# A change to a kernel

A Trainium2 kernel in raw Bass. Each change is traced through the code before it is run; then its result is given, and at the end why.

## The inputs

The reference program's inputs, by name, type and shape:

~~~text
x: float32 [3125, 64]
src: int32 [100000]
dst: int32 [100000]
edge_attr_32: float32 [100000, 32]
edge_attr_64: float32 [100000, 64]
L0_gnn_W1: float32 [5, 64, 128]
L0_gnn_b1: float32 [5, 128]
L0_gnn_W2: float32 [5, 128, 64]
L0_gnn_b2: float32 [5, 64]
L0_gnn_We1: float32 [5, 32, 64]
L0_gnn_be1: float32 [5, 64]
L0_gnn_We2: float32 [5, 64, 64]
L0_gnn_be2: float32 [5, 64]
L0_gnn_res_w: float32 [5]
L0_gnn_dot_scale: float32 [5]
L0_gnn_ln_g: float32 [5, 64]
L0_gnn_ln_b: float32 [5, 64]
L1_gnn_weight: float32 [64, 64]
L1_gnn_bias: float32 [64]
L2_gnn_l1_wq: float32 [64, 128]
L2_gnn_l1_bq: float32 [128]
L2_gnn_l1_wk: float32 [64, 128]
L2_gnn_l1_bk: float32 [128]
L2_gnn_l1_wv: float32 [64, 128]
L2_gnn_l1_bv: float32 [128]
L2_gnn_l1_ws: float32 [64, 64]
L2_gnn_l1_bs: float32 [64]
L2_gnn_l2_wq: float32 [64, 128]
L2_gnn_l2_bq: float32 [128]
L2_gnn_l2_wk: float32 [64, 128]
L2_gnn_l2_bk: float32 [128]
L2_gnn_l2_wv: float32 [64, 128]
L2_gnn_l2_bv: float32 [128]
L2_gnn_l2_ws: float32 [64, 64]
L2_gnn_l2_bs: float32 [64]
~~~

## The kernel

This version passes the check below. Parts that the changes do not touch are left out, as marked.

~~~python
from contextlib import ExitStack
import concourse.bass as bass
from concourse import mybir
ALU = mybir.AluOpType
ACT = mybir.ActivationFunctionType
F32 = mybir.dt.float32
BF16 = mybir.dt.bfloat16
I32 = mybir.dt.int32
# ... lines 9 to 14 stand in the diff
D = 64
E = 100000
DA = 32
LAYERS = 5
HEADS = 2
W = -(-N // P)
NP = W * P
TAIL = N - (W - 1) * P
EP = 125
ET = E // EP
GT = 8
QUAD = 4
TILES = -(-((E + W * W * (P - 1)) // P + W * (QUAD - 1)) // 32) * 32
NG = TILES // GT
U = 4
TRIPS = NG // U
IDS = D + LAYERS * D
ROW = IDS + 2
# ... lines 33 to 38 left out
JB = 4
IB = ET // JB
CC = 20
NCHUNK = IB // CC
CS = 8
SR = 4
QT = IB // CS
# ... lines 46 to 53 left out
G_LAG, S_LAG = 1, 5
RING = 4
PAIRS = NG + 8
# ... lines 57 to 59 left out
NQ = TILES // QUAD
# ... lines 61 to 64 left out
    def __init__(self, eng, sem, base=0):
        self.eng, self.sem, self.base, self.n = eng, sem, base, 0
# ... lines 67 to 70 left out
def graph_kernel(nc, x_in, src_in, dst_in, a32_in, a64_in, w1_in, b1_in, w2_in, b2_in, we1_in, be1_in,
                 we2_in, be2_in, resw_in, dots_in, lng_in, lnb_in, gw_in, gb_in, conv_in, out):
    with ExitStack() as ctx:
        def sb(name, shape, dt=F32):
            return ctx.enter_context(nc.sbuf_tensor(name, shape, dt))
        def sem(name):
            return ctx.enter_context(nc.semaphore(name))
        def dram(name, shape, dt=F32):
            return nc.dram_tensor(name, shape, dt, kind="Internal").ap()
# ... lines 80 to 86 stand in the diff
        iotap = sb("iotap", [P, 1])
        ident = sb("ident", [P, P])
# ... lines 89 to 92 left out
        offs = sb("offs", [1, TILES], I32)
        deg = sb("deg", [P, 2, W])
# ... lines 95 to 102 stand in the diff
        cols = sb("cols", [P, 4])
        scale = sb("scale", [P, 1])
# ... lines 105 to 107 left out
        BIG = 46976
        big = sb("big", [P, BIG])
        def carver(at=0):
            at = [at]
            def carve(*shape, dt=F32):
                n = 1
                for s in shape:
                    n *= s
                words = -(-n * {F32: 4, I32: 4, U32: 4, BF16: 2, U16: 2, U8: 1}[dt] // 4)
                v = big[:, at[0]:at[0] + words]
                at[0] += words
                assert at[0] <= BIG, (at[0], BIG)
                if dt != F32:
                    v = v.bitcast(dt)
                if len(shape) == 2:
                    v = v.rearrange("p (a b) -> p a b", a=shape[0])
                if len(shape) == 3:
                    v = v.rearrange("p (a b c) -> p a b c", a=shape[0], b=shape[1])
                return v
            carve.at = at
            return carve
        carve = carver()
# ... lines 130 to 134 left out
        after = carver(b_base)
# ... lines 136 to 144 left out
        kw = carve(ET)
# ... lines 146 to 169 stand in the diff
        pjv = carve(4)
        pj_i = carve(4, dt=I32)
        fj_i = carve(P, dt=I32)
# ... lines 173 to 179 stand in the diff
        cum = carve(2, W)
# ... lines 181 to 186 left out
        gio = carve(TILES)
# ... lines 188 to 194 stand in the diff
        cnt_base = b_base + 3 * ET + 2 * ET + 4 * ET
# ... lines 196 to 200 left out
        carve = carver(b_base)
        cmat = carve(W * W * P, dt=U16)
        rowst = carve(RING, GT, 2)
# ... lines 204 to 211 stand in the diff
        carve = carver()
# ... lines 213 to 216 left out
        xT = carve(NP)[0:D, :]
# ... lines 218 to 225 stand in the diff
        msg = carve(2, 512)
        res = carve(2, 512)
        parts = carve(RING, 3, 512, dt=BF16)
        hot = carve(RING, GT * P, dt=BF16)
# ... lines 230 to 232 left out
        carve = carver(c_base)
# ... lines 234 to 250 left out
        def bank(b, n=1):
            return ps[:, b * 512:(b + n) * 512]
# ... lines 253 to 256 left out
        pG = [pA, pB, pC, pD]
# ... lines 258 to 274 left out
        lhot_made = sem("lhot_made")
# ... lines 276 to 296 left out
        row_loaded = [sem(f"row_loaded{r}") for r in range(RING)]
        row_pooled = [sem(f"row_pooled{r}") for r in range(RING)]
        cmat_zeroed = sem("cmat_zeroed")
        ids_masked = sem("ids_masked")
        hots_ready = sem("hots_ready")
# ... lines 302 to 309 stand in the diff
        deg_ready = sem("deg_ready")
# ... lines 311 to 320 left out
        tab_hi = sem("tab_hi")
        tab_res = sem("tab_res")
# ... lines 323 to 329 stand in the diff
        m_ready = sem("m_ready")
        hi_ready = sem("hi_ready")
# ... lines 332 to 338 stand in the diff
        mask_done = sem("mask_done")
        mask_stored = sem("mask_stored")
        lnc_free = sem("lnc_free")
        scattered = sem("scattered")
# ... lines 343 to 372 left out
        PE, DVE, SP = mybir.EngineType.PE, mybir.EngineType.DVE, mybir.EngineType.SP
        POOL, SCALAR = mybir.EngineType.Pool, mybir.EngineType.Activation
        SP_SHARE, POOL_SHARE, ACT_SHARE = (0, 3), (3, 6), (6, 8)
        SOFT = 16 * (POOL_SHARE[1] - POOL_SHARE[0])
        HARD = 16 * GT - SOFT
        CLAMPED = "the table was clamped when it was made on the chip"
        def hold(eng):
            eng.nop(nofuse=True)
        def nodes(t):
            return t.rearrange("(w p) f -> p w f", p=P)
        def flat(t):
            return t.rearrange("p w f -> p (w f)")
# ... lines 385 to 388 left out
        def each(v, n):
            return v.unsqueeze(1).to_broadcast([v.shape[0], n, v.shape[1]])
# ... lines 391 to 394 left out
        class Step:
            def __init__(self, t, r):
                self.t, self.r = t, r
            def lag(self, k):
                return Step(self.t + (self.r - k) // U, (self.r - k) % U)
            @property
            def known(self):
                return isinstance(self.t, int)
            @property
            def i(self):
                return self.t * U + self.r
            def live(self, k=0):
                g = self.lag(k)
                return not g.known or 0 <= g.i < NG
        def steps(eng, body, aside=None):
# ... lines 410 to 418 left out
            for i in range(NG, NG + S_LAG):
                body(Step(i // U, i % U))
        def past(i, k):
# ... lines 422 to 448 stand in the diff
            sp.dma_start(dst_i[0:EP, :], dst_in.rearrange("(p t) -> p t", p=EP)).then_inc(ids_loaded, 16)
            a64_v = a64_in.rearrange("(p t) f -> p t f", p=EP)
            a32_v = a32_in.rearrange("(p t) f -> p t f", p=EP)
            def load_stage(t, j):
                tiles = bass.ds(j * IB + t * CS, CS)
                sp.dma_start(stage[0:EP, j, :, 0:D], a64_v[:, tiles, :]).then_inc(stage_loaded[j], 16)
                sp.dma_start(attr[0:EP, j, :, :], a32_v[:, tiles, :]).then_inc(attr_loaded[j], 16)
# ... lines 456 to 477 left out
            def load_keys(t, j):
                r = j % 2
                own = bass.ds(j * QT + t, 1)
# ... lines 481 to 509 left out
            for j in range(JB):
                sp.wait_ge(rows_sent[j], QT * 16 * CS)
            sp.wait_ge(tail_zeroed, 16)
            barrier(sp, "sorted")
            def store_unpacked(t, r):
                i = t * U + r
                sp.wait_ge(ohs_kept, i * 2 + 2)
                hold(sp)
                sp.dma_start(ohsD[bass.ds(i, 1)].rearrange("o p f -> (o p) f"), ohsT[:, r % 2, :]).then_inc(unpacked_stored[r % 2], 16)
                sp.wait_ge(hots_ready, i * 2 + 2)
# ... lines 520 to 533 stand in the diff
            cm = cmat.rearrange("p (w f) -> p w f", w=W)
            for a in range(0, W, 5):
                sp.dma_start(cntD[a:a + 5].rearrange("w p f -> p w f"), cm[:, a:a + 5, :]).then_inc(cmat_stored, 16)
            for k in range(2):
                sp.wait_ge(unpacked_stored[k], NG // 2 * 16)
            for r in range(RING):
                sp.wait_ge(dst_stored[r], TRIPS * 16)
# ... lines 541 to 543 left out
# ... lines 544 to 576 stand in the diff
                    v = v[bass.ds(l, 1)]
# ... lines 578 to 612 left out
        def _(pool):
# ... lines 614 to 620 left out
# ... lines 621 to 627 stand in the diff
            chain(pool.affine_select(out=ident[:, :], in_=ident[:, :], compare_op=ALU.not_equal, fill=1.0, base=0,
                                     pattern=[[-1, P]], channel_multiplier=1))
            pool.tensor_copy(identb[:, :], ident[:, :])
            pool.tensor_copy(iota1b[:, :], iota1[:, :])
            chain(pool.affine_select(out=tri, in_=tri, compare_op=ALU.is_gt, fill=0.0, base=0,
                                     pattern=[[-1, P]], channel_multiplier=1))
# ... lines 634 to 645 left out
            pool.memset(cmat.bitcast(F32)[:, half:], 0.0).then_inc(cmat_zeroed, 1)
            def mask_ids(t, r):
                i = t * U + r
                pool.wait_ge(row_loaded[r], t * HARD + HARD)
                pool.wait_ge(row_pooled[r], t * SOFT + SOFT)
                if past(i, 2):
                    pool.wait_ge(hots_ready, i * 2 - 2)
                    hold(pool)
                span = bass.ds(i * GT, GT)
# ... lines 655 to 691 stand in the diff
                    pool.dma_start(cload[k % RAW], cntD[bass.ds(l * MASKS + k, 1)].rearrange("o p f -> (o p) f")).then_inc(c_loaded, 16)
                def keep(k):
                    pool.dma_start(maskD[bass.ds(l * MASKS + k, 1)].rearrange("o p f -> (o p) f"), lnc[k % RAW]).then_inc(mask_stored, 16)
# ... lines 695 to 725 left out
        def _(act):
# ... lines 727 to 751 left out
            def stage_ids(t, j):
                tiles = bass.ds(j * IB + t * CS, CS)
# ... lines 754 to 782 left out
            def keep(t, r):
                i = t * U + r
                if past(i, 2):
# ... lines 786 to 806 stand in the diff
# ... lines 807 to 809 left out
            def root(nth):
                act.wait_ge(var_ready, nth)
                act.activation(st[:, 4, :], st[:, 3, :], ACT.Sqrt).then_inc(root_ready, 1)
            def copy_turned(first):
                for k, (a, b) in enumerate(CHUNKS):
                    act.wait_ge(n_turned, first + (k + 1))
# ... lines 816 to 824 stand in the diff
                    act.wait_ge(m_ready, base + g.i + 1)
                    if not g.known or g.i >= RING:
                        act.wait_ge(scattered, base + g.lag(RING).i + 1)
                    if positive:
                        act.activation(parts[:, g.r, 0, :], msg[:, g.r % 2, :], ACT.Relu).then_inc(hi_ready, 1)
                    else:
                        act.copy(parts[:, g.r, 0, :], msg[:, g.r % 2, :]).then_inc(hi_ready, 1)
            def middle(s, base):
                if s.live(3):
                    g = s.lag(3)
# ... lines 835 to 847 stand in the diff
# ... lines 848 to 913 left out
        def _(pe):
# ... lines 915 to 938 left out
            def turn_attr(t, j):
# ... lines 940 to 943 left out
                own = attr[0:EP, j, :, :].rearrange("p c f -> p (c f)")
# ... lines 945 to 947 left out
            def look_up(t, j):
                i = t * JB + j
                pe.wait_ge(lhot_made, i + 1)
# ... lines 951 to 958 stand in the diff
                n = P if p < 2 else D
                if past(at, 1):
                    pe.wait_ge(e_biased, at)
# ... lines 962 to 965 left out
            def edge_down(t, j, p):
                i = t * JB + j
                n = P if p < 2 else D
                for h in range(2 if p < 2 else 1):
# ... lines 970 to 972 left out
                    to = bank(4 + h)[0:EP, :]
# ... lines 974 to 976 left out
                    tiles = [(h, c) for c in range(4)] if p < 2 else [(k, c) for k in range(2) for c in range(4)]
# ... lines 978 to 1008 left out
            def count_group(t, r):
                i = t * U + r
                for h in range(2):
# ... lines 1012 to 1018 stand in the diff
                        last = pe.matmul(bank(4 + (r % 2) * 2 + h)[:, j * P:(j + 1) * P], ohD[:, r, m, :], ohS[:, r % 2, m, :], start=True, stop=True)
# ... lines 1020 to 1026 left out
            pe.wait_ge(ohs_kept, NG * 2)
            pe.matmul(bank(0)[:, 0:W], onesf, degin[:, :], start=True, stop=True).then_inc(total_made, 1)
            barrier(pe, "unpacked")
            def turn(src, first):
                for k, (a, b) in enumerate(CHUNKS):
                    if k >= 2:
                        pe.wait_ge(n_copied, first + (k - 1))
# ... lines 1034 to 1036 left out
                    last.then_inc(n_turned, 1)
# ... lines 1038 to 1061 stand in the diff
                                             start=False, stop=False, skip_group_check=True)
                    last.then_inc(scattered, 1)
            with pe.Fori(0, LAYERS) as l:
# ... lines 1065 to 1082 left out
                    last.then_inc(n_down, 1)
# ... lines 1084 to 1101 stand in the diff
            turn(t2, LAYERS * NCH)
# ... lines 1103 to 1173 left out
        def _(dve):
# ... lines 1175 to 1189 left out
            for s in range(NCHUNK):
                if s >= 2:
                    dve.wait_ge(counted, s - 1)
                for j in range(JB):
# ... lines 1194 to 1200 stand in the diff
            chain(dve.tensor_scalar(pj_i[:, 2:3], pj_i[:, 0:1], 31, None, ALU.bitwise_and))
# ... lines 1202 to 1236 left out
            dve.tensor_copy(tabT[:, 0, :], init)
# ... lines 1238 to 1243 stand in the diff
            bc(dve.scalar_tensor_tensor(be2v[0:3, :], be2h[0:3, :], step2[0:3, 0:1], be2r[0:3, :], ALU.mult, ALU.add))
# ... lines 1245 to 1250 left out
            def leaky(t, j, p):
                i = t * JB + j
                at = i * 3 + p
                n = P if p < 2 else D
                dve.wait_ge(e_biased, at + 1)
# ... lines 1256 to 1258 left out
                dve.scalar_tensor_tensor(hid[0:n, k, :, :], hb[0:n, k, :, :], 0.1, hb[0:n, k, :, :], ALU.mult, ALU.max).then_inc(e_act, 1)
            def find_slots(t, j):
                i = t * JB + j
                r = j % 2
                base = j * IB + t * CS
# ... lines 1264 to 1270 stand in the diff
                    last = dve.scalar_tensor_tensor(junk[0:EP, c * EP:(c + 1) * EP], keyb[0:EP, r, c * EP:(c + 1) * EP], key[0:EP, bass.ds(base + c, 1)],
                                                    tri[0:EP, 0:EP], ALU.is_equal, ALU.mult, accum_out=rank[0:EP, bass.ds(base + c, 1)])
                last.then_inc(ranked, 1)
                leaky(t, j, 0)
# ... lines 1275 to 1281 stand in the diff
                tiles = bass.ds(base, CS)
                dve.tensor_tensor(slotf[0:EP, tiles], rank[0:EP, tiles], first[0:EP, tiles], ALU.add).then_inc(slot_ready, 1)
# ... lines 1284 to 1312 left out
            dve.wait_ge(acc_summed, 1)
# ... lines 1314 to 1320 stand in the diff
            chain(dve.tensor_scalar(valid, tmpk, iotap[:, 0:1], None, ALU.is_gt))
# ... lines 1322 to 1327 left out
            kv_i, kw_i, kc_i = ki
            chain(dve.tensor_copy(kv_i, tmpk[0:1, :]))
# ... lines 1330 to 1345 stand in the diff
            dve.wait_ge(cmat_zeroed, 1)
            dve.memset(onesf, 1.0)
            def one_hots(t, r, m):
# ... lines 1349 to 1355 left out
                dve.tensor_scalar(ohS[:, r % 2, m, :], iota1b[:, :], idm[:, r % 2, m:m + 1], None, ALU.is_equal)
# ... lines 1357 to 1372 stand in the diff
                one_hots(0, 0, m)
            for r in range(U):
                count_tiles(0, r)
            with dve.Fori(1, TRIPS - 1) as t:
                for r in range(U):
# ... lines 1378 to 1388 stand in the diff
            chain(dve.tensor_reduce(total[:, 0:1], bank(0)[:, 0:W], AX_X, ALU.add))
# ... lines 1390 to 1400 left out
            def norm(ch, to, affine, nth):
# ... lines 1402 to 1406 left out
                dve.tensor_scalar(st[:, 3, :], st[:, 2, :], 1.0 / D, LN_EPS, ALU.mult, ALU.add).then_inc(var_ready, 1)
                dve.wait_ge(root_ready, nth)
                ch(dve.reciprocal(st[:, 5, :], st[:, 4, :]))
                ch(dve.tensor_tensor(to, t1, over(st[:, 5, :], D), ALU.mult))
                if affine:
                    ch(dve.tensor_tensor(to, to, each(rowb[:, 1, :], W), ALU.mult))
                    ch(dve.tensor_tensor(to, to, each(rowb[:, 2, :], W), ALU.add))
# ... lines 1414 to 1422 stand in the diff
                    dve.wait_ge(gathered, base + g.i + 1)
                    if not g.known or g.i >= 2:
                        dve.wait_ge(res_ready, base + g.lag(2).i + 1)
                    got = pG[g.r][:, :]
                    if kind == "edge":
                        dve.wait_ge(edge_loaded[g.r], (nth * TRIPS + g.t) * HARD + HARD)
                        dve.wait_ge(edge_pooled[g.r], (nth * TRIPS + g.t) * SOFT + SOFT)
                        dve.tensor_tensor(msg[:, g.r % 2, :], got, edge[:, g.r, :, :].rearrange("p c f -> p (c f)"), ALU.mult).then_inc(m_ready, 1)
# ... lines 1431 to 1455 left out
            with dve.Fori(0, LAYERS) as l:
                dve.wait_ge(weights, l * (16 * WEIGHT_DMAS) + 16 * WEIGHT_DMAS)
                def node_act(k):
# ... lines 1459 to 1462 left out
                    dve.scalar_tensor_tensor(hidn[:, k % 2, 0:n], hbn[:, k % 2, 0:n], 0.1, hbn[:, k % 2, 0:n], ALU.mult, ALU.max).then_inc(n_act, 1)
                node_act(0)
                for k, (a, b) in enumerate(CHUNKS):
# ... lines 1466 to 1468 left out
                    dve.tensor_tensor(tab[:, a:b, :], pAB[k % 2][:, 0:(b - a) * D].rearrange("p (w f) -> p w f", w=b - a),
# ... lines 1470 to 1475 stand in the diff
                def fix_counts(k, c):
# ... lines 1477 to 1496 left out
            norm(chain, x, False, LAYERS + 1)
# ... lines 1498 to 1503 stand in the diff
# ... lines 1504 to 1506 left out
            for k, (a, b) in enumerate(CHUNKS):
                dve.wait_ge(n_down, LAYERS * NCH + k + 1)
                dve.tensor_copy(flat(tab[:, a:b, :]), pAB[k % 2][:, 0:(b - a) * D]).then_inc(tab_ready, 1)
# ... lines 1510 to 1614 left out
~~~

## The check

Each version is built for the chip and then run in the instruction-level simulator with its race detector on. The run must end, and the outputs must be finite and agree with the reference within bounds. A version can fail by a data race, a semaphore race, a deadlock, NaN or inf, wrong values, a read of memory that it has not written, or a refusal by the build. The simulator fills memory that was never written with NaN and refuses most reads of bytes that still belong to an earlier tile.

## Change 1, to the kernel above

~~~diff
--- before.py
+++ after.py
@@ -9,6 +9,7 @@
 U32 = mybir.dt.uint32
 U16 = mybir.dt.uint16
 U8 = mybir.dt.uint8
+F8 = mybir.dt.float8e4
 AX_X = mybir.AxisListType.X
 P = 128
 N = 3125
@@ -80,7 +81,7 @@
         rows = dram("rows", (ROWS, ROW))
         keyT = dram("keyT", (ET, EP))
         blkT = dram("blkT", (ET, EP), BF16)
-        ohsD = dram("ohsD", (NG, P, GT * P), BF16)
+        ohsD = dram("ohsD", (NG, P, GT * P), U8)
         ohdD = dram("ohdD", (NG, P, GT * P), BF16)
         maskD = dram("maskD", (W, P, NP))
         cntD = dram("cntD", (W, P, NP), U16)
@@ -95,8 +96,9 @@
         degin = sb("degin", [P, W])
         excess = sb("excess", [P, 2])
         vq = sb("vq", [P, NQ])
-        pairs = sb("pairs", [1, PAIRS, GT], I32)
-        bucket = sb("bucket", [1, TILES], I32)
+        pairs = sb("pairs", [1, PAIRS, GT // 2], I32)
+        vtab = sb("vtab", [1, NQ], I32)
+        bucket = sb("bucket", [1, TILES // 2], I32)
         st = sb("st", [P, 8, W])
         w1 = sb("w1", [D, 2 * D])
         w2 = sb("w2", [2 * D, D])
@@ -146,24 +148,28 @@
         key = carve(ET)
         blk = carve(ET)
         cnt = carve(IB, W)
-        tabT = carve(IB + 1, W)
         shared = carve.at[0]
         ohv = [carve(JB * CC, 32, dt=BF16) for _ in range(2)]
         ohw = [carve(JB * CC, W + 1, dt=BF16) for _ in range(2)]
         carve = carver(shared)
         keyb = carve(2, CS * EP)
         blkb = carve(2, CS * EP, dt=BF16)
-        lhot = carve(2, CS * EP)
+        lhot = carve(2, CS * EP + 4, dt=BF16)
+        tabh = carve(IB + 1, 2, W, dt=BF16)
         keyS = carve(len(KEYS), EP)
         blkS = carve(len(KEYS), EP + 1, dt=BF16)
         stage = carve(SR, CS, ROW)
         attr = carve(SR, CS, DA)
         sidx = carve(SR, CS, dt=U32)
+        late = carve.at[0]
         slotf = carve(ET)
         rank = carve(ET)
         first = carve(ET)
         junk = carve(TILES)
-        junk2 = carve(CS, W)
+        junk2 = carve(CS, 2 * W)
+        tmpk = carve(TILES)
+        assert carve.at[0] - late >= (IB + 1) * W
+        tabT = big[:, late:late + (IB + 1) * W].rearrange("p (i w) -> p i w", w=W)
         tri = carve(P)
         ones = carve(P)
         fjv = carve(2, P)
@@ -173,7 +179,7 @@
         sumj = carve(P)
         prej = carve(P)
         vtri = carve(P)
-        wid = carve(W)
+        wid = carve(2 * W)
         csum = carve(W)
         nn = carve(2, W)
         nn_i = carve(W, dt=I32)
@@ -188,7 +194,6 @@
         flat_cnt = cnt.rearrange("p i w -> p (i w)")
         acc3 = [flat_cnt[:, k * TILES:(k + 1) * TILES] for k in range(3)]
         acc4 = junk
-        tmpk = carve(TILES)
         oft = big[:, b_base:b_base + TILES]
         ki = [big[0:1, shared + k * TILES:shared + (k + 1) * TILES].bitcast(I32) for k in range(3)]
         assert 3 * TILES <= 5 * CS * EP
@@ -204,8 +209,9 @@
         idm = carve(2, 2 * GT)
         ohS = carve(2, GT, P, dt=BF16)
         ohD = carve(RING, GT, P, dt=BF16)
-        ohsT = carve(2, GT * P, dt=BF16)
+        ohsT = carve(2, GT * P, dt=U8)
         dq = carve(NQ)
+        dqr = carve(2 * U)
         dqj = carve(NQ)
         onesf = carve(P)
         total = carve(W)
@@ -218,8 +224,10 @@
         c_base = carve.at[0]
         tab = carve(W, D)
         tres = carve(W, D)
-        tabp = [carve(W, D, dt=BF16) for _ in range(3)]
-        ohsR = carve(RING, GT * P, dt=BF16)
+        tabq = carve(W, 3 * D, dt=BF16)
+        tabp = [tabq[:, :, c * D:(c + 1) * D] for c in range(3)]
+        slices = carve(RING, 2, 3 * D, dt=BF16)
+        ohsR = carve(RING, GT * P, dt=U8)
         edge = carve(RING, GT, D)
         hbn = carve(2, 512)
         hidn = carve(2, 512)
@@ -302,8 +310,9 @@
         half_done = sem("half_done")
         dst_stored = [sem(f"dst_stored{r}") for r in range(RING)]
         ohs_kept = sem("ohs_kept")
+        dq_kept = sem("dq_kept")
         unpacked_stored = [sem(f"unpacked_stored{r}") for r in range(2)]
-        c_added = sem("c_added")
+        c_added = [sem(f"c_added{m}") for m in range(GT)]
         total_made = sem("total_made")
         cmat_ready = sem("cmat_ready")
         cmat_stored = sem("cmat_stored")
@@ -323,7 +332,8 @@
         tab_mid = sem("tab_mid")
         tab_lo = sem("tab_lo")
         l_chain = sem("l_chain")
-        ohs_loaded = [sem(f"ohs_loaded{r}") for r in range(RING)]
+        ohs_loaded = [sem(f"ohs_loaded{r}") for r in range(RING // 2)]
+        sliced = sem("sliced")
         edge_loaded = [sem(f"edge_loaded{r}") for r in range(RING)]
         edge_pooled = [sem(f"edge_pooled{r}") for r in range(RING)]
         gathered = sem("gathered")
@@ -332,7 +342,7 @@
         res_ready = sem("res_ready")
         mid_ready = sem("mid_ready")
         lo_ready = sem("lo_ready")
-        hot_loaded = [sem(f"hot_loaded{r}") for r in range(RING)]
+        hot_loaded = [sem(f"hot_loaded{r}") for r in range(RING // 2)]
         c_loaded = sem("c_loaded")
         ln_made = sem("ln_made")
         fix_chain = sem("fix_chain")
@@ -422,27 +432,35 @@
             return not isinstance(i, int) or i >= k
         def chunk(t, j, k):
             return t + (j + k) // JB, (j + k) % JB
-        def load_edges(eng, engine, s, lo, hi, col, landed):
+        def starts(engine, t, lo, hi):
+            n = (hi - lo) * U
             _, v = nc.values_load_multi_w_load_instructions(
-                offs[0:1, bass.ds(s.i * GT + lo, hi - lo)], engines=(engine,), min_val=0, max_val=E, skip_runtime_bounds_check_because=CLAMPED)
+                offs[0:1, bass.ds(t * n + lo * NG, n)], engines=(engine,), min_val=0, max_val=E, skip_runtime_bounds_check_because=CLAMPED)
+            return v
+        def load_edges(eng, v, s, lo, hi, col, landed):
             for j in range(lo, hi):
-                eng.dma_start(edge[:, s.r, j, :], rows[bass.ds(v[j - lo], P), col]).then_inc(landed[s.r], 16)
-        def load_ids(eng, engine, i, r, lo, hi, landed):
-            _, v = nc.values_load_multi_w_load_instructions(
-                offs[0:1, bass.ds(i * GT + lo, hi - lo)], engines=(engine,), min_val=0, max_val=E, skip_runtime_bounds_check_because=CLAMPED)
+                eng.dma_start(edge[:, s.r, j, :], rows[bass.ds(v[s.r * (hi - lo) + j - lo], P), col]).then_inc(landed[s.r], 16)
+        def load_ids(eng, v, r, lo, hi, landed):
             for j in range(lo, hi):
-                eng.dma_start(rowst[:, r, j, :], rows[bass.ds(v[j - lo], P), IDS:ROW]).then_inc(landed[r], 16)
+                eng.dma_start(rowst[:, r, j, :], rows[bass.ds(v[r * (hi - lo) + j - lo], P), IDS:ROW]).then_inc(landed[r], 16)
+        def halves(v, top):
+            return [y.with_bounds(min_val=0, max_val=top) for x in v for y in (x & 0xFFFF, x >> 16)]
         def blocks(engine, at):
             _, v = nc.values_load_multi_w_load_instructions(
-                pairs[0:1, :, :].rearrange("o a b -> o (a b)")[0:1, bass.ds(at * GT, GT)], engines=(engine,),
+                pairs[0:1, :, :].rearrange("o a b -> o (a b)")[0:1, bass.ds(at * (GT // 2), GT)], engines=(engine,),
                 min_val=0, max_val=((W - 1) * D << 16) + (W - 1) * D, skip_runtime_bounds_check_because=CLAMPED)
-            return ([(x & 0xFFFF).with_bounds(min_val=0, max_val=(W - 1) * D) for x in v],
-                    [(x >> 16).with_bounds(min_val=0, max_val=(W - 1) * D) for x in v])
+            w = halves(v, (W - 1) * D)
+            return w[:GT], w[GT:]
+        def tables_of(engine, t):
+            _, v = nc.values_load_multi_w_load_instructions(
+                vtab[0:1, bass.ds(t * (2 * U), 2 * U)], engines=(engine,), min_val=0, max_val=(W - 1) * 3 * D,
+                skip_runtime_bounds_check_because=CLAMPED)
+            return v
         def bucket_of(engine, at):
             _, v = nc.values_load_multi_w_load_instructions(
-                bucket[0:1, bass.ds(at * GT, GT)], engines=(engine,), min_val=0,
-                max_val=((W - 1) << 26) + ((W - 1) << 20) + W * W - 1, skip_runtime_bounds_check_because=CLAMPED)
-            return v
+                bucket[0:1, bass.ds(at * (GT // 2), GT)], engines=(engine,), min_val=0,
+                max_val=((W * W - 1) << 16) + W * W - 1, skip_runtime_bounds_check_because=CLAMPED)
+            return halves(v, W * W - 1)
         @block.sync
         def _(sp):
             sp.dma_start(src_i[0:EP, :], src_in.rearrange("(p t) -> p t", p=EP)).then_inc(ids_loaded, 16)
@@ -520,14 +538,16 @@
                 hold(sp)
                 sp.dma_start(ohdD[bass.ds(i, 1)].rearrange("o p f -> (o p) f"),
                              ohD[:, r, :, :].rearrange("p a b -> p (a b)")).then_inc(dst_stored[r], 16)
+            v = starts(SP, 0, *SP_SHARE)
             for r in range(RING):
-                load_ids(sp, SP, r, r, *SP_SHARE, row_loaded)
+                load_ids(sp, v, r, *SP_SHARE, row_loaded)
             with sp.Fori(0, TRIPS - 1) as t:
+                v = starts(SP, t + 1, *SP_SHARE)
                 for r in range(U):
-                    store_unpacked(t, r)
                     sp.wait_ge(ids_masked, t * U + (r + 1))
                     hold(sp)
-                    load_ids(sp, SP, t * U + (r + U), r, *SP_SHARE, row_loaded)
+                    load_ids(sp, v, r, *SP_SHARE, row_loaded)
+                    store_unpacked(t, r)
             for r in range(U):
                 store_unpacked(TRIPS - 1, r)
             sp.wait_ge(cmat_ready, 1)
@@ -544,33 +564,38 @@
             sp.wait_ge(const_ready, 2)
             sp.dma_start(x[0:TAIL, W - 1, :], x_in[(W - 1) * P:N, :]).then_inc(x_loaded, 16)
             def load_group(s):
-                sp.dma_start(ohsR[:, s.r, :], ohsD[bass.ds(s.i, 1)].rearrange("o p f -> (o p) f")).then_inc(ohs_loaded[s.r], 16)
+                sp.dma_start(ohsR[:, s.r:s.r + 2, :], ohsD[bass.ds(s.i, 2)].rearrange("g p f -> p g f")).then_inc(ohs_loaded[s.r // 2], 16)
             def load_hot(s, base):
                 if not s.known or s.i >= RING:
-                    sp.wait_ge(scattered, base + s.lag(RING).i + 1)
+                    sp.wait_ge(scattered, base + s.lag(RING).i + 2)
                     hold(sp)
-                sp.dma_start(hot[:, s.r, :], ohdD[bass.ds(s.i, 1)].rearrange("o p f -> (o p) f")).then_inc(hot_loaded[s.r], 16)
+                sp.dma_start(hot[:, s.r:s.r + 2, :], ohdD[bass.ds(s.i, 2)].rearrange("g p f -> p g f")).then_inc(hot_loaded[s.r // 2], 16)
             def load_pass(base, col):
-                def step(s):
-                    if not s.known or s.i >= RING:
-                        sp.wait_ge(gathered, base + s.lag(RING).i + 1)
+                v = []
+                def step(s, lag):
+                    if col is not None and s.r == 0:
                         hold(sp)
-                    load_group(s)
+                        v[:] = starts(SP, s.t, *SP_SHARE)
+                    if s.r % 2 == 0:
+                        if not s.known or s.i >= RING:
+                            sp.wait_ge(gathered, base + s.lag(RING).i + 2)
+                            hold(sp)
+                        load_group(s)
+                        if lag is not None:
+                            load_hot(s.lag(lag), base)
                     if col is not None:
                         if not s.known or s.i >= RING:
                             sp.wait_ge(m_ready, base + s.lag(RING).i + 1)
                             hold(sp)
-                        load_edges(sp, SP, s, *SP_SHARE, col, edge_loaded)
+                        load_edges(sp, v, s, *SP_SHARE, col, edge_loaded)
                 for i in range(RING):
-                    step(Step(0, i))
-                    load_hot(Step(0, i), base)
+                    step(Step(0, i), 0)
                 for i in range(RING):
-                    step(Step(1, i))
+                    step(Step(1, i), None)
                 with sp.Fori(2, TRIPS) as t:
                     for r in range(U):
-                        step(Step(t, r))
-                        load_hot(Step(t, r).lag(RING), base)
-                for r in range(U):
+                        step(Step(t, r), RING)
+                for r in range(0, U, 2):
                     load_hot(Step(TRIPS - 1, r), base)
             with sp.Fori(0, LAYERS) as l:
                 def layer(v):
@@ -621,7 +646,7 @@
             pool.iota(iota1[:, :], pattern=[[1, P]], base=1, channel_multiplier=0, allow_small_or_imprecise_dtypes=True)
             pool.iota(iotap[:, :], pattern=[[0, 1]], base=0, channel_multiplier=1, allow_small_or_imprecise_dtypes=True)
             pool.iota(pj_i[:, 0:1], pattern=[[0, 1]], base=0, channel_multiplier=1)
-            pool.iota(wid, pattern=[[1, W]], base=0, channel_multiplier=0, allow_small_or_imprecise_dtypes=True)
+            pool.iota(wid, pattern=[[0, 2], [1, W]], base=0, channel_multiplier=0, allow_small_or_imprecise_dtypes=True)
             pool.iota(gio, pattern=[[1, TILES]], base=0, channel_multiplier=0, allow_small_or_imprecise_dtypes=True)
             pool.iota(fjv[:, 0, :], pattern=[[1, JB], [0, 32]], base=0, channel_multiplier=0, allow_small_or_imprecise_dtypes=True)
             pool.iota(fjv[:, 1, :], pattern=[[0, JB], [1, 32]], base=0, channel_multiplier=0, allow_small_or_imprecise_dtypes=True)
@@ -655,37 +680,42 @@
                 for k in range(2):
                     last = pool.tensor_tensor(idm[:, r % 2, k * GT:(k + 1) * GT], rowst[:, r, :, k], valid[:, span], ALU.mult)
                 last.then_inc(ids_masked, 1)
-            def more_ids(t, r):
+            def more_ids(t, r, v):
                 pool.wait_ge(ids_masked, t * U + (r + 1))
                 hold(pool)
-                load_ids(pool, POOL, t * U + (r + U), r, *POOL_SHARE, row_pooled)
+                load_ids(pool, v, r, *POOL_SHARE, row_pooled)
+            v = starts(POOL, 0, *POOL_SHARE)
             for r in range(RING):
-                load_ids(pool, POOL, r, r, *POOL_SHARE, row_pooled)
+                load_ids(pool, v, r, *POOL_SHARE, row_pooled)
+            v = starts(POOL, 1, *POOL_SHARE)
             for r in range(U):
                 mask_ids(0, r)
-                more_ids(0, r)
+                more_ids(0, r, v)
             with pool.Fori(1, TRIPS - 1) as t:
+                v = starts(POOL, t + 1, *POOL_SHARE)
                 for r in range(U):
                     mask_ids(t, r)
-                    more_ids(t, r)
+                    more_ids(t, r, v)
             for r in range(U):
                 mask_ids(TRIPS - 1, r)
             barrier(pool, "unpacked")
             pool.memset(x[:, W - 1, :], 0.0)
             pool.drain().then_inc(const_ready, 1)
             def edges(base, col, a, b):
-                def one(s):
+                def one(s, v):
                     if not s.known or s.i >= RING:
                         pool.wait_ge(m_ready, base + s.lag(RING).i + 1)
                         hold(pool)
-                    load_edges(pool, POOL, s, *POOL_SHARE, col, edge_pooled)
+                    load_edges(pool, v, s, *POOL_SHARE, col, edge_pooled)
                 if a == 0:
+                    v = starts(POOL, 0, *POOL_SHARE)
                     for r in range(U):
-                        one(Step(0, r))
+                        one(Step(0, r), v)
                     a = 1
                 with pool.Fori(a, b) as t:
+                    v = starts(POOL, t, *POOL_SHARE)
                     for r in range(U):
-                        one(Step(t, r))
+                        one(Step(t, r), v)
             pool.drain().then_inc(lnc_free, RAW)
             with pool.Fori(0, LAYERS) as l:
                 def counts(k):
@@ -786,21 +816,29 @@
                     act.wait_ge(unpacked_stored[r % 2], t * 32 + 16 * (r // 2))
                 for h in range(2):
                     act.wait_ge(half_done, i * 2 + (h + 1))
-                    act.activation(ohsT[:, r % 2, h * 512:(h + 1) * 512], bank((r % 2) * 2 + h), ACT.Copy,
-                                   accum_out=dq[:, bass.ds(i * 2 + h, 1)]).then_inc(ohs_kept, 1)
-            def more_ids(t, r):
+                    hold(act)
+                    act.activation(ohsT[:, r % 2, h * 512:(h + 1) * 512].bitcast(F8), bank((r % 2) * 2 + h), ACT.Copy, saturate=False,
+                                   accum_out=dqr[:, r * 2 + h:r * 2 + h + 1]).then_inc(ohs_kept, 1)
+                if r == U - 1:
+                    act.wait_ge(ohs_kept, i * 2 + 2)
+                    act.copy(dq[:, bass.ds(t * (2 * U), 2 * U)], dqr).then_inc(dq_kept, 1)
+                    act.wait_ge(dq_kept, t + 1)
+            def more_ids(t, r, v):
                 act.wait_ge(ids_masked, t * U + (r + 1))
                 hold(act)
-                load_ids(act, SCALAR, t * U + (r + U), r, *ACT_SHARE, row_loaded)
+                load_ids(act, v, r, *ACT_SHARE, row_loaded)
+            v = starts(SCALAR, 0, *ACT_SHARE)
             for r in range(RING):
-                load_ids(act, SCALAR, r, r, *ACT_SHARE, row_loaded)
+                load_ids(act, v, r, *ACT_SHARE, row_loaded)
+            v = starts(SCALAR, 1, *ACT_SHARE)
             for r in range(U):
+                more_ids(0, r, v)
                 keep(0, r)
-                more_ids(0, r)
             with act.Fori(1, TRIPS - 1) as t:
+                v = starts(SCALAR, t + 1, *ACT_SHARE)
                 for r in range(U):
+                    more_ids(t, r, v)
                     keep(t, r)
-                    more_ids(t, r)
             for r in range(U):
                 keep(TRIPS - 1, r)
             act.wait_ge(deg_ready, 2)
@@ -816,9 +854,9 @@
                     act.copy(xT[:, a * P:b * P], pT[k % 2][0:D, 0:(b - a) * P]).then_inc(n_copied, 1)
             def table_parts(nth, all_ready):
                 act.wait_ge(tab_ready, all_ready)
-                act.copy(flat(tabp[0]), flat(tab)).then_inc(tab_hi, 1)
+                act.copy(tabp[0], tab).then_inc(tab_hi, 1)
                 act.wait_ge(tab_res, nth + 1)
-                act.copy(flat(tabp[1]), flat(tres)).then_inc(tab_mid, 1)
+                act.copy(tabp[1], tres).then_inc(tab_mid, 1)
             def upper(s, base, positive):
                 if s.lag(2).live():
                     g = s.lag(2)
@@ -835,13 +873,17 @@
                     act.wait_ge(res_ready, base + g.i + 1)
                     act.copy(parts[:, g.r, 1, :], res[:, g.r % 2, :]).then_inc(mid_ready, 1)
             def edge_pass(base, positive, col, aside=None):
+                v = list(starts(SCALAR, 0, *ACT_SHARE))
                 for r in range(U):
-                    load_edges(act, SCALAR, Step(0, r), *ACT_SHARE, col, edge_loaded)
+                    load_edges(act, v, Step(0, r), *ACT_SHARE, col, edge_loaded)
                 def body(s):
+                    if s.r == 0 and (not s.known or RING <= s.i < NG):
+                        hold(act)
+                        v[:] = starts(SCALAR, s.t, *ACT_SHARE)
                     upper(s, base, positive)
                     if not s.known or RING <= s.i < NG:
                         hold(act)
-                        load_edges(act, SCALAR, s, *ACT_SHARE, col, edge_loaded)
+                        load_edges(act, v, s, *ACT_SHARE, col, edge_loaded)
                     middle(s, base)
                 steps(act, body, aside)
             with act.Fori(0, LAYERS) as l:
@@ -951,8 +993,8 @@
                 if past(i, 1):
                     pe.wait_ge(slot_ready, i)
                 for c in range(CS):
-                    last = pe.matmul(bank(6)[0:EP, c * W:(c + 1) * W], lhot[:, j % 2, c * EP:(c + 1) * EP],
-                                     tabT.rearrange("p i w -> p (i w)")[:, bass.ds(t * (CS * W) + c * W, W)], start=True, stop=True)
+                    last = pe.matmul(bank(6)[:, c * 2 * W:(c + 1) * 2 * W], lhot[:, j % 2, c * EP:c * EP + P],
+                                     tabh.rearrange("p i k w -> p (i k w)")[:, bass.ds(t * (CS * 2 * W) + c * 2 * W, 2 * W)], start=True, stop=True)
                 last.then_inc(looked, 1)
             def edge_up(t, j, p):
                 at = (t * JB + j) * 3 + p
@@ -1012,7 +1054,7 @@
                     pe.wait_ge(hots_ready, i * 2 + (h + 1))
                     if past(i, 2):
                         pe.wait_ge(ohs_kept, i * 2 + (h - 3))
-                        pe.wait_ge(c_added, i * GT + (4 * h - 12))
+                        pe.wait_ge(c_added[4 * h + 3], i - 1)
                     for j in range(4):
                         m = 4 * h + j
                         pe.matmul(bank((r % 2) * 2 + h)[:, j * P:(j + 1) * P], ohS[:, r % 2, m, :], identb[:, :], start=True, stop=True)
@@ -1038,24 +1080,25 @@
             def open_sums():
                 for b in range(4):
                     pe.matmul(bank(b), zerob[:, :], zerob[:, 0:1].to_broadcast([P, 512]), start=True, stop=False, skip_group_check=True)
-            def gather(s, v, base, nth):
+            def gather(s, base, nth):
                 if s.live(G_LAG):
                     g = s.lag(G_LAG)
-                    pe.wait_ge(ohs_loaded[g.r], (nth * TRIPS + g.t) * 16 + 16)
+                    pe.wait_ge(ohs_loaded[g.r // 2], (nth * TRIPS + g.t) * 16 + 16)
+                    pe.wait_ge(sliced, base + g.i + 1)
                     if not g.known or g.i >= RING:
                         pe.wait_ge(m_ready, base + g.lag(RING).i + 1)
+                    hold(pe)
                     for q in range(0, GT, QUAD):
-                        part = [flat(tabp[c])[:, bass.ds(v[q], D)] for c in range(3)]
                         for j in range(q, q + QUAD):
                             for c in range(3):
-                                last = pe.matmul(pG[g.r][:, j * D:(j + 1) * D], ohsR[:, g.r, j * P:(j + 1) * P],
-                                                 part[c], start=(c == 0), stop=(c == 2))
+                                last = pe.matmul(pG[g.r][:, j * D:(j + 1) * D], ohsR[:, g.r, j * P:(j + 1) * P].bitcast(F8),
+                                                 slices[:, g.r, q // QUAD, c * D:(c + 1) * D], start=(c == 0), stop=(c == 2))
                     last.then_inc(gathered, 1)
             def scatter(s, w, base, nth):
                 if s.live(S_LAG):
                     g = s.lag(S_LAG)
                     pe.wait_ge(lo_ready, base + g.i + 1)
-                    pe.wait_ge(hot_loaded[g.r], (nth * TRIPS + g.t) * 16 + 16)
+                    pe.wait_ge(hot_loaded[g.r // 2], (nth * TRIPS + g.t) * 16 + 16)
                     for j in range(GT):
                         for c in range(3):
                             last = pe.matmul(pacc[:, bass.ds(w[j], D)], hot[:, g.r, j * P:(j + 1) * P], parts[:, g.r, c, j * D:(j + 1) * D],
@@ -1084,18 +1127,22 @@
                 open_sums()
                 pe.wait_ge(tab_lo, l + 1)
                 hold(pe)
+                two = []
                 def body(s):
-                    v, w = blocks(PE, s.i)
-                    scatter(s, w, l * NG, l)
-                    gather(s, v, l * NG, l)
+                    if s.r % 2 == 0:
+                        two[:] = blocks(PE, s.i)
+                    scatter(s, two[s.r % 2], l * NG, l)
+                    gather(s, l * NG, l)
                 steps(pe, body)
                 pe.drain().then_inc(summed, 1)
             barrier(pe, "L0")
             def plain_pass(base, nth):
+                two = []
                 def body(s):
-                    v, w = blocks(PE, s.i)
-                    scatter(s, w, base, nth)
-                    gather(s, v, base, nth)
+                    if s.r % 2 == 0:
+                        two[:] = blocks(PE, s.i)
+                    scatter(s, two[s.r % 2], base, nth)
+                    gather(s, base, nth)
                 steps(pe, body)
                 pe.drain().then_inc(summed, 1)
             pe.wait_ge(x_ready, LAYERS + 2)
@@ -1194,7 +1241,7 @@
                     cut = slice(s * CC, (s + 1) * CC)
                     dve.tensor_tensor(ohv[s % 2][0:EP, j * CC:(j + 1) * CC, :], each(fjv[0:EP, 1, 0:32], CC),
                                       over(kv_v[0:EP, j, cut], 32), ALU.is_equal)
-                    last = dve.tensor_tensor(ohw[s % 2][0:EP, j * CC:(j + 1) * CC, 0:W], each(wid[0:EP, :], CC),
+                    last = dve.tensor_tensor(ohw[s % 2][0:EP, j * CC:(j + 1) * CC, 0:W], each(wid[0:EP, 0:W], CC),
                                              over(kw_v[0:EP, j, cut], W), ALU.is_equal)
                 last.then_inc(hots_made, 1)
             chain(dve.tensor_scalar(pj_i[:, 1:2], pj_i[:, 0:1], 5, None, ALU.logical_shift_right))
@@ -1238,6 +1285,9 @@
             for w in range(W):
                 last = dve.tensor_tensor_scan(tabT[:, 1:IB + 1, w], cnt[:, :, w], zrow[:, 0:IB], init[:, w:w + 1], ALU.add, ALU.add)
             chain(last)
+            chain(dve.tensor_copy(tabh[:, :, 0, :], tabT))
+            chain(dve.tensor_tensor(tabh[:, :, 1, :], tabT, tabh[:, :, 0, :], ALU.subtract))
+            chain(dve.memset(lhot[:, :, CS * EP:], 0.0))
             dve.wait_ge(edge_weights, 16 * EDGE_DMAS)
             bc = Chain(dve, be2_chain)
             bc(dve.tensor_copy(be2h[0:3, :], be2r[0:3, :]))
@@ -1264,7 +1314,7 @@
                 dve.wait_ge(key_loaded[r], t * 64 + (j // 2 * 32 + 32))
                 if past(i, 2):
                     dve.wait_ge(looked, i - 1)
-                dve.tensor_scalar(lhot[:, r, :], blkb[:, r, :], iotap[:, 0:1], None, ALU.is_equal).then_inc(lhot_made, 1)
+                dve.tensor_scalar(lhot[:, r, 0:CS * EP], blkb[:, r, :], iotap[:, 0:1], None, ALU.is_equal).then_inc(lhot_made, 1)
                 if past(i, 1):
                     dve.wait_ge(slot_chain, i)
                 for c in range(CS):
@@ -1275,7 +1325,7 @@
                 dve.wait_ge(looked, i + 1)
                 for c in range(CS):
                     last = dve.scalar_tensor_tensor(junk2[0:EP, c, :], wid[0:EP, :], kw[0:EP, bass.ds(base + c, 1)],
-                                                    bank(6)[0:EP, c * W:(c + 1) * W], ALU.is_equal, ALU.mult, accum_out=first[0:EP, bass.ds(base + c, 1)])
+                                                    bank(6)[0:EP, c * 2 * W:(c + 1) * 2 * W], ALU.is_equal, ALU.mult, accum_out=first[0:EP, bass.ds(base + c, 1)])
                 last.then_inc(slot_chain, 1)
                 leaky(t, j, 1)
                 dve.wait_ge(slot_chain, i + 1)
@@ -1314,7 +1364,10 @@
             chain(dve.tensor_tensor(oft, tmpk, sums0, ALU.subtract))
             dve.drain().then_inc(acc_read, 1)
             chain(dve.tensor_scalar(oft, oft, float(E), None, ALU.min))
-            chain(dve.tensor_copy(offs[0:1, :], oft[0:1, :]))
+            tiles = oft[0:1, :].rearrange("o (g k) -> o g k", k=GT)
+            for lo, hi in (SP_SHARE, POOL_SHARE, ACT_SHARE):
+                last = dve.tensor_copy(offs[0:1, lo * NG:hi * NG].rearrange("o (g k) -> o g k", k=hi - lo), tiles[:, :, lo:hi])
+            chain(last)
             dve.wait_ge(acc_summed, 2)
             chain(dve.tensor_tensor(tmpk, sums3, oft, ALU.subtract))
             dve.drain().then_inc(acc_read, 1)
@@ -1330,16 +1383,15 @@
             chain(dve.tensor_copy(kw_i, oft[0:1, :]))
             chain(dve.scalar_tensor_tensor(tmpk[0:1, :], oft[0:1, :], float(W), tmpk[0:1, :], ALU.mult, ALU.add))
             chain(dve.tensor_copy(kc_i, tmpk[0:1, :]))
-            chain(dve.tensor_scalar(bucket[0:1, :], kv_i, 20, None, ALU.logical_shift_left))
-            chain(dve.tensor_tensor(kc_i, kc_i, bucket[0:1, :], ALU.bitwise_or))
-            chain(dve.tensor_scalar(bucket[0:1, :], kw_i, 26, None, ALU.logical_shift_left))
-            chain(dve.tensor_tensor(bucket[0:1, :], kc_i, bucket[0:1, :], ALU.bitwise_or))
-            flat_pairs = pairs[0:1, :, :].rearrange("o a b -> o (a b)")
+            chain(dve.tensor_scalar(vtab[0:1, :], kv_i.rearrange("o (q k) -> o q k", k=QUAD)[:, :, 0], 3 * D, None, ALU.mult))
+            def two_in_one(to, of, shift):
+                of = of.rearrange("o (a b) -> o a b", b=2)
+                chain(dve.tensor_scalar(to, of[:, :, 0], shift, None, ALU.logical_shift_left))
+                chain(dve.tensor_scalar(of[:, :, 1], of[:, :, 1], shift + 16, None, ALU.logical_shift_left))
+                chain(dve.tensor_tensor(to, to, of[:, :, 1], ALU.bitwise_or))
+            two_in_one(bucket[0:1, :], kc_i, 0)
             chain(dve.memset(pairs[0:1, :, :], 0))
-            chain(dve.tensor_scalar(flat_pairs[:, G_LAG * GT:G_LAG * GT + TILES], kv_i, 6, None, ALU.logical_shift_left))
-            chain(dve.tensor_scalar(kw_i, kw_i, 22, None, ALU.logical_shift_left))
-            late = flat_pairs[:, S_LAG * GT:S_LAG * GT + TILES]
-            chain(dve.tensor_tensor(late, late, kw_i, ALU.bitwise_or))
+            two_in_one(pairs[0:1, S_LAG:S_LAG + NG, :].rearrange("o a b -> o (a b)"), kw_i, 6)
             barrier(dve, "sorted")
             half = W * W * P // 4
             dve.memset(cmat.bitcast(F32)[:, 0:half], 0.0)
@@ -1357,16 +1409,19 @@
                 last = dve.tensor_scalar(ohD[:, r, m, :], iota1b[:, :], idm[:, r % 2, GT + m:GT + m + 1], None, ALU.is_equal)
                 if m % 4 == 3:
                     last.then_inc(hots_ready, 1)
+            two = []
             def count_tiles(t, r):
                 i = t * U + r
-                at = [(x & 0xFFFFF).with_bounds(min_val=0, max_val=W * W - 1) for x in bucket_of(DVE, i)]
+                if r % 2 == 0:
+                    hold(dve)
+                    two[:] = bucket_of(DVE, i)
                 for m in range(GT):
                     if m % 4 == 0:
                         dve.wait_ge(half_done, i * 2 + (m // 4 + 1))
-                    own = cmat[:, bass.ds(at[m] * P, P)]
+                    own = cmat[:, bass.ds(two[r % 2 * GT + m] * P, P)]
                     if past(i, 1) or m:
-                        dve.wait_ge(c_added, i * GT + m)
-                    dve.tensor_tensor(own, own, bank(4 + (r % 2) * 2 + m // 4)[:, (m % 4) * P:(m % 4 + 1) * P], ALU.add).then_inc(c_added, 1)
+                        dve.wait_ge(c_added[(m - 1) % GT], i + (1 if m else 0))
+                    dve.tensor_tensor(own, own, bank(4 + (r % 2) * 2 + m // 4)[:, (m % 4) * P:(m % 4 + 1) * P], ALU.add).then_inc(c_added[m], 1)
                     if not past(i, NG - 1) or not isinstance(i, int):
                         one_hots(*chunk(t, r, 1), m)
             for m in range(GT):
@@ -1378,11 +1433,12 @@
                     count_tiles(t, r)
             for r in range(U):
                 count_tiles(TRIPS - 1, r)
-            dve.wait_ge(c_added, NG * GT)
+            for m in range(GT):
+                dve.wait_ge(c_added[m], NG)
             dve.drain().then_inc(cmat_ready, 1)
             chain(dve.tensor_reduce(degin[:, :], cmat.rearrange("p (w f) -> p w f", w=W), AX_X, ALU.add))
             dve.drain().then_inc(deg_ready, 1)
-            dve.wait_ge(ohs_kept, NG * 2)
+            dve.wait_ge(dq_kept, TRIPS)
             for v in range(W):
                 chain(dve.scalar_tensor_tensor(dqj, vq[:, :], float(v), dq, ALU.is_equal, ALU.mult, accum_out=deg[:, 0, v:v + 1]))
             dve.wait_ge(total_made, 1)
@@ -1414,9 +1470,21 @@
             sums = pacc[:, 0:W * D]
             def table_parts(nth):
                 dve.wait_ge(tab_hi, nth + 1)
-                dve.tensor_tensor(flat(tres), flat(tab), flat(tabp[0]), ALU.subtract).then_inc(tab_res, 1)
+                dve.tensor_tensor(tres, tab, tabp[0], ALU.subtract).then_inc(tab_res, 1)
                 dve.wait_ge(tab_mid, nth + 1)
-                dve.tensor_tensor(flat(tabp[2]), flat(tres), flat(tabp[1]), ALU.subtract).then_inc(tab_lo, 1)
+                dve.tensor_tensor(tabp[2], tres, tabp[1], ALU.subtract).then_inc(tab_lo, 1)
+            names = []
+            def slice_tables(s, base):
+                if s.live(0):
+                    if s.r == 0:
+                        hold(dve)
+                        names[:] = tables_of(DVE, s.t)
+                    if not s.known or s.i >= RING:
+                        dve.wait_ge(gathered, base + s.lag(RING).i + 1)
+                        hold(dve)
+                    for q in range(2):
+                        last = dve.tensor_copy(slices[:, s.r, q, :], flat(tabq)[:, bass.ds(names[s.r * 2 + q], 3 * D)])
+                    last.then_inc(sliced, 1)
             def message(s, base, kind, nth):
                 if s.live(2):
                     g = s.lag(2)
@@ -1470,6 +1538,7 @@
                                       each(rowb[:, 0, :], b - a), ALU.add).then_inc(tab_ready, 1)
                 table_parts(l)
                 def body(s):
+                    slice_tables(s, l * NG)
                     message(s, l * NG, "edge", l)
                     rest(s, l * NG, "edge")
                     lower(s, l * NG)
@@ -1498,6 +1567,7 @@
             barrier(dve, "L0")
             def plain_pass(base, kind):
                 def body(s):
+                    slice_tables(s, base)
                     message(s, base, kind, LAYERS)
                     rest(s, base, kind)
                     lower(s, base)
~~~

### Trace

1. Hunks in order.
   - Names: `F8` is added, and `ohsD` becomes U8.
   - Tables: `pairs` and `bucket` are packed two tiles to a word, and `vtab` is new.
   - Edge carve: `tabT` now overlays `slotf`..`tmpk`. `lhot` is bf16 with 4 pad columns, `tabh` is new, and `junk2` and `wid` double.
   - Unpack carve: `ohsT` is U8 and `dqr` is new.
   - Pass carve: `tabq` holds the three parts side by side. `slices` is new and `ohsR` is U8.
   - Semaphores: `dq_kept` and `sliced` are new, `c_added` has 8 members, and `ohs_loaded` and `hot_loaded` are per pair.
   - Loaders: `starts`, `halves`, `blocks`, `tables_of` and `bucket_of`.
   - SP: id loads move before stores, and one-hots load in pairs.
   - Pool and ACT: starts are loaded once per trip. ACT writes fp8 one-hots and gathers counts in `dqr`.
   - PE: split look-up, fp8 gather from `slices`, paired `blocks`.
   - DVE: `tabh`, strided `offs`, packing, `count_tiles`, `table_parts`, and the new `slice_tables`.

2. Constants. W=25, and TILES = (100000+625*127)//128 + 75 = 1476, rounded to 1504. So NG=188, TRIPS=47, NQ=376, PAIRS=196, IB=200.

3. Packed words. `two_in_one` ORs the even tile (shift s) with the odd tile (shift s+16), and `halves` yields low then high, so order is kept. `bucket` at i=186 reads words 744..751 of 752. `pairs` fills groups 5..192, and `blocks(PE, 192)` reads groups 192 and 193 of 196. For r=1, `two[1]` is group s.i+1 of the even load, as wanted. `vtab` tops out at 24*192=4608, and 4608+192=4800 is exactly the width of `tabq`.

4. `offs`. SP's part starts at 0, Pool's at 3*188, ACT's at 6*188. `starts` reads t*n+lo*NG, and `v[s.r*(hi-lo)+j-lo]` picks the group's own tile. At t=46 SP reads 552..563 of 564.

5. Does the overlay of `tabT` lose data? The fields after `late` total 3*800+1504+400+1504=5808 words, against 201*25=5025. The printed reads of `tabT` end with `chain(dve.tensor_tensor(tabh[:, :, 1, :], ...))`, before `find_slots` writes `junk` and `rank`. Whether an omitted line uses those fields while `tabT` is live cannot be seen.

6. Is the split look-up exact? Slots stay near 100000, below 2^17, where the bf16 step is 512. The residue is at most 256, an exact bf16 integer. `lhot` at c=7 reads columns 875..1002 of 1004, with the tail set by the chained memset. Output uses 8*50=400 columns of bank 6. The DVE sums both halves through the doubled `wid` in fp32.

7. fp8 one-hots hold only 0 and 1, so no precision goes. `ohsT` is in SBUF, so the rule about narrow PSUM writes does not apply. The Trainium skill does not say whether fp8 stationary with bf16 moving is refused; nothing printed shows a refusal.

8. `dqr`. Group r writes columns 2r and 2r+1. At r=3 ACT waits `ohs_kept` at 8t+8, copies 8 values to `dq`, and waits `dq_kept` at t+1 before reuse. DVE waits `dq_kept` at TRIPS.

9. `c_added`. Tile m waits for the preceding tile: member m-1 at i+1, or member 7 at i when m is 0. PE's old value i*8+4h-12 meant group i-2 through tile 4h+3, which is member 4h+3 at i-1. The chain stays complete.

10. Can the id reordering lock? ACT and SP wait `ids_masked` for group i, which needs `hots_ready` of i-2, hence counting of i-3, hence `ohs_kept` of i-5. ACT has kept through i-1 and SP has stored through i-1. It moves on.

11. Paired loads. At even i, SP waits `gathered` for i-4 and i-3. Gathering i-3 comes after scattering i-7, whose hot pair (i-8, i-7) SP loaded at step i-4. `load_hot` of (i-4, i-3) waits for scattering of i-7, already reached. Hot trips 1..45 load in the loop, and 46 after it. One 16 per pair per trip matches `(nth*TRIPS+g.t)*16+16`.

12. `slices`: writers and waits. DVE fills slot s.r and increments `sliced`; PE waits `base + g.i + 1`. Reuse waits `gathered` of s-4. At step s, `message` needs group s-2, whose slices were made at step s-2. Neither a write-after-read fault nor a cycle shows here.

13. `slices`: the source. Who writes `tabq` before the first copy reads it? Parts 0 and 1 come from ACT, and DVE waits `tab_hi` and `tab_mid` for them. Part 2 is the last line of `table_parts` on DVE: `dve.tensor_tensor(tabp[2], tres, tabp[1], ALU.subtract).then_inc(tab_lo, 1)`. Next on DVE at s=0 come `hold(dve)`, the load of `names`, and `dve.tensor_copy(slices[:, s.r, q, :], flat(tabq)[:, bass.ds(names[...], 3 * D)])`. That window of 192 columns includes the 64 of `tabp[2]`.

14. Is anything ordering that write before that read? For s.i<RING the `gathered` wait is skipped. `hold` is a nop, which carries no wait on completion. The printed wait on `tab_lo` is `pe.wait_ge(tab_lo, l + 1)`, on PE, which in the printed lines no longer reads `tabp`. Previously PE was the reader, so that wait covered it; the read has moved to DVE and the wait has not.

15. Does order on one queue close it? The Trainium skill's VectorE page says the drain does not make a same-engine read-after-write safe: without a semaphore, a copy of the tail of a just-written tile sees stale columns. The kernel acts accordingly, with `chain`, `slot_chain` and `c_added` waits for DVE on DVE. Even the `tres` read in `table_parts` is ordered, by `tab_res` through ACT to `tab_mid`. The omitted lines 1477 to 1496 hold the call of `steps`; a wait on `tab_lo` there cannot be excluded, but the old code gave DVE no reason for one. `plain_pass` opens with the same `slice_tables`.

16. Ranking. Packing, addresses, pair counts and progress all hold. The unordered read of `tabp[2]` occurs at the first group of layer 0, on every schedule, since no printed increment is waited on between the two instructions. The forecast is a race reported on `tabq` between the DVE subtract and the first slice copy; smaller doubts are the overlay of `tabT` and the fp8 operand.

Verdict before the run: it fails with a data race (chance of passing: 23 in 100).

### Result

The version failed with a data race.

~~~text
RaceCondition: Single-core race (core 0)
READ(big) without proper synchronization with prior op WRITE(big) which is DVE instruction #6899, but this READ is only synchronized with DVE instructions through #6898.
Prior Instruction I-26090 : DVE TensorTensor wait:S[tab_mid]>=R[DVE_tmp_26085] out=[dt.bfloat16@big_set+25728:[[93952, 128], [192, 25], [1, 64]]] in=[dt.float32@big_set+11200:[[46976, 128], [1, 1600]], dt.bfloat16@big_set+25664:[[93952, 128], [192, 25], [1, 64]]] op=AluOpType.subtract  update:S[tab_lo]++1
Current Instruction I-26109 : DVE TensorCopy out=[dt.bfloat16@big_set+30400:[[93952, 128], [1, 192]]] in=[dt.bfloat16@big_set:R[DVE_tmp_26114][[93952, 128], [1, 192]]] 
~~~

## Trying a fix

Steps 13 to 15 found this fault. I-26090 is the `tabp[2]` subtract, DVE #6899, which increments `tab_lo`; I-26109 is the first copy into `slices`, ordered only through #6898. Waiting inside `table_parts` covers the layers and `plain_pass`.

~~~diff
--- before.py
+++ after.py
@@ -1474,4 +1474,5 @@
                 dve.wait_ge(tab_mid, nth + 1)
                 dve.tensor_tensor(tabp[2], tres, tabp[1], ALU.subtract).then_inc(tab_lo, 1)
+                dve.wait_ge(tab_lo, nth + 1)
             names = []
             def slice_tables(s, base):
~~~

Each call of `table_parts` increments `tab_lo` once, so `nth + 1` is the count that names its own subtract, as with `tab_hi` and `tab_mid`. The increment depends on nothing after the wait, so no deadlock arises, and the next increment follows the wait on DVE. The message came from the first slice copy, so the paired loads and the fp8 gather of the pass are largely unrun; a second fault there is the main risk. Chance of passing: 82 in 100.

The patched version passed the check.

The run confirms that the wait in `table_parts` clears the race and that no second fault shows in the simulator; the patched version was not run on a chip. It cures the fault and keeps the whole change. It gives up only the overlap of the subtract with the `hold` and the load of `names`. That it also covers `plain_pass` rests on left-out lines, since the printed call is `table_parts(l)`. A wait on `tab_lo` on DVE before the first slice copy of each pass would order the same pair; it was not run.

## Why change 1 failed

The rule that decides the case is that one VectorE queue does not make a read-after-write safe: the read has to be ordered after the writer's completion, by a wait on it, by a chain of waits through another engine or by an explicit drain. That the queue does not make it safe comes from the run's message and from the Trainium skill's VectorE page. Before the change PE was the reader, and `pe.wait_ge(tab_lo, l + 1)` protected it. On a chip (not run) the stale bytes that the page measured for a copy are the written tile's tail; whether this first window reaches them depends on data and on the register load's time, so harm is unclear.

The trace in hindsight. The forecast was right, for the right cause. Steps 13 to 15 decided it and hold. Recounted and holding: TILES 1504, the 5808 words against 5025, `bucket` words 744..751, `offs` 552..563, the `lhot` end at 1002 and the `c_added` values. Step 15 left open a `tab_lo` wait in left-out lines; the message shows none took effect. Step 16's two smaller doubts, the `tabT` overlay and the fp8 operand, are closed for the build and simulator by the patched version, which keeps both; on a chip they are not run.

To carry over. When a read moves to another engine, check that every write it reads is ordered before it on the new engine, directly or through other waits. That holds also where the new engine made the write itself: on VectorE, queue order alone does not order the read.
